# A change to a kernel

A Trainium2 kernel in raw Bass. Each change is traced through the code before it is run; then its result is given, and at the end why.

## The inputs

From the reference program:

~~~python
kernel_name = 'mk_perceiver_d2_seqx_r4_f9fba0'
~~~

The reference program's inputs, by name, type and shape:

~~~text
x: float32 [1, 256, 512]
ctx_2048: float32 [1, 4096, 512]
L0_xattn_Wq: float32 [512, 2048]
L0_xattn_Wk: float32 [512, 2048]
L0_xattn_Wv: float32 [512, 2048]
L0_xattn_Wo: float32 [2048, 512]
L0_attn_W_qkv: float32 [512, 1536]
L0_attn_W_out: float32 [512, 512]
L0_attn_b_out: float32 [512]
L0_ffn_W_up: float32 [512, 512]
L0_ffn_W_down: float32 [512, 512]
L0_ffn_W_gate: float32 [8, 512]
L0_ffn_W_expert: float32 [512, 512]
L1_xattn_W_qkv: float32 [1536, 512]
L1_xattn_W_o: float32 [512, 512]
L1_xattn_beta_q: float32 []
L1_xattn_beta_k: float32 []
L1_xattn_gate: float32 []
L1_xattn_log_tau: float32 []
L1_attn_W_qkv: float32 [512, 1536]
L1_attn_b_qkv: float32 [1536]
L1_attn_W_proj: float32 [512, 512]
L1_attn_b_proj: float32 [512]
L1_ffn_router_w: float32 [64, 512]
L1_ffn_w1: float32 [64, 192, 512]
L1_ffn_v1: float32 [64, 192, 512]
L1_ffn_w2: float32 [64, 192, 512]
~~~

## The kernel

This version passes the check below. Parts that the changes do not touch are left out, as marked.

~~~python
from contextlib import ExitStack
import numpy as np
import concourse.bass as bass
from concourse import mybir
F32 = mybir.dt.float32
F32R = mybir.dt.float32r
BF16 = mybir.dt.bfloat16
U32 = mybir.dt.uint32
ALU = mybir.AluOpType
ACT = mybir.ActivationFunctionType
AX = mybir.AxisListType
P = 128
T, D = 256, 512
TT, DT = T // P, D // P
NKV = 4096
KVT = NKV // P
# ... lines 17 to 20 left out
SH, SHD = 16, 32
# ... lines 22 to 32 left out
def matmuls(e, dst, terms):
    for n, (lhs, rhs) in enumerate(terms):
        last = e.matmul(dst, lhs, rhs, start=(n == 0), stop=(n == len(terms) - 1))
    return last
def three_pass(pairs):
    return [t for (lh, ll), (rh, rl) in pairs for t in ((lh, rh), (ll, rh), (lh, rl))]
class Steps:
    def __init__(self, sem):
        self.sem, self.count = sem, 0
    def done(self, instruction):
        self.count += 1
        instruction.then_inc(self.sem, 1)
    def wait(self, e):
        e.wait_ge(self.sem, self.count)
def build(nc, a, out):
    ctx = ExitStack()
    with ctx:
        def sems(names):
            return [ctx.enter_context(nc.semaphore(n)) for n in names.split()]
        def sb(name, shape, dt=F32, scope=ctx):
            return scope.enter_context(nc.sbuf_tensor(name, shape, dt))
# ... lines 54 to 61 left out
        xT = sb("xT", [P, DT, T])
# ... lines 63 to 71 left out
        banks = [ctx.enter_context(nc.psum_tensor(f"bank{i}", [P, 512], F32)) for i in range(6)]
        twin = ctx.enter_context(nc.psum_tensor("bank67", [P, 1024], F32))
        consts_set, = sems("consts_set")
        ln_var, ln_rstd, ln_xn, ln_turned, ln_xT, vector_step = sems("ln_var ln_rstd ln_xn ln_turned ln_xT vector_step")
        own = Steps(vector_step)
# ... lines 77 to 84 left out
        def norm_stats(e, n, i):
            own.done(e.bn_stats(stats[:, i, :], x[:, i, :]))
            own.wait(e)
            own.done(e.bn_aggr(meanvar[:, i, :], stats[:, i, :]))
            own.wait(e)
            e.tensor_scalar(vareps[:, i:i + 1], meanvar[:, i, 1:2], EPS, None, ALU.add).then_inc(ln_var, 1)
# ... lines 91 to 99 left out
        def stay_awake(e, bank, count):
            for _ in range(count):
                e.matmul(bank[:, 0:P], ident[:], ident[:], start=True, stop=True)
# ... lines 103 to 107 left out
        def norm_move(e, n, i, bank):
            e.wait_ge(ln_turned, TT * n + i + 1)
            e.copy(xT[:, :, i * P:(i + 1) * P], bank.rearrange("p (c t) -> p c t", c=4)).then_inc(ln_xT, 1)
# ... lines 111 to 139 left out
        x_in, wqo_in, wk_in, wv_in = sems("x_in wqo_in wk_in wv_in")
        ctx_in = sems("ctx_in0 ctx_in1 ctx_in2 ctx_in3")
        half_in, = sems("half_in")
        spilled = sems("spilled0 spilled1")
        v_in = sems("v_in0 v_in1 v_in2 v_in3")
        wk_rounded, wk_split, wv_rounded, wv_split, ctx_rounded, ctx_split = sems(
            "wk_rounded wk_split wv_rounded wv_split ctx_rounded ctx_split")
        q_projected, q_rounded, q_split, k_projected, k_rounded, k_split = sems(
            "q_projected q_rounded q_split k_projected k_rounded k_split")
        scored, s_stored, max_folded, max_ready, shifted, raised, e_rounded, e_split, e_summed = sems(
            "scored s_stored max_folded max_ready shifted raised e_rounded e_split e_summed")
        v_projected, v_rounded, v_split, weighed = sems("v_projected v_rounded v_split weighed")
        o_moved, sum_folded, sum_ready, sum_inverted, y_projected, x_added = sems(
# ... lines 153 to 193 left out
        def sync_cross(e):
# ... lines 195 to 216 left out
            def spill(u):
                g, kt = divmod(u, KVT)
# ... lines 219 to 262 left out
        def tensor_cross(e):
            def project_q(h):
# ... lines 265 to 271 left out
                matmuls(e, banks[Q_BANK][:, 0:T], [(wq_raw[:, c, :], xT[:, c, :]) for c in range(DT)]).then_inc(q_projected, 1)
# ... lines 273 to 288 left out
            def scores(h, j):
                n = h * NCH + j
                hi, lo, _ = k_place(n)
                e.wait_ge(k_split, n + 1)
                if j == 0:
                    e.wait_ge(q_split, h + 1)
                if n:
                    e.wait_ge(s_stored, n)
                for i in range(CT):
                    kk = slice(i * P, (i + 1) * P)
                    t = matmuls(e, twin[:, i * T:(i + 1) * T], three_pass([((hi[:, kk], lo[:, kk]), (q_hi[:], q_lo[:]))]))
                t.then_inc(scored, 1)
            def project_v(u):
                g, kt = divmod(u, KVT)
# ... lines 303 to 399 left out
        def scalar_cross(e):
            def round_wk(h):
# ... lines 402 to 404 left out
                e.copy(wk_hi[:], wk_raw[:]).then_inc(wk_rounded, 1)
            def round_wv(g, c=0):
                raw, hi, _, sem, value, _ = wv_piece(g, c)
# ... lines 408 to 410 left out
                e.copy(hi, raw).then_inc(wv_rounded, 1)
# ... lines 412 to 416 left out
            def round_ctx(j):
                b, value = landing[j]
                for n, cs in enumerate(CTX_HALVES if j == 0 else (slice(0, DT),)):
# ... lines 420 to 423 left out
                    e.copy(cT_hi[:, j, cs], ctx_raw[b][:, cs]).then_inc(ctx_rounded, 1)
            def round_k(h, j):
                n = h * NCH + j
                hi, _, b = k_place(n)
# ... lines 428 to 430 left out
                e.copy(hi[:], banks[b][:]).then_inc(k_rounded, 1)
            def store_scores(h, j):
# ... lines 433 to 443 left out
                e.copy(S[:, j * CT:(j + 1) * CT, :].rearrange("p a t -> p (a t)"), twin[:]).then_inc(s_stored, 1)
# ... lines 445 to 449 left out
            def round_e(h, j):
# ... lines 451 to 456 left out
                e.copy(e_place(n)[0][:], S[:, j * CT:(j + 1) * CT, :]).then_inc(e_rounded, 1)
            def round_v(u):
# ... lines 459 to 462 left out
                e.copy(place_of[:, :, 0, :].bitcast(F32R), banks[b][:].rearrange("p (q d) -> p q d", q=HPQ)).then_inc(v_rounded, 1)
            def move_o(h):
# ... lines 465 to 467 left out
                e.copy(oT[:], banks[O_BANK][:, 0:T]).then_inc(o_moved, 1)
# ... lines 469 to 548 left out
            e.copy(esum_t[:], banks[SUM_BANK][:, 0:T]).then_inc(sum_folded, 1)
        def vector_cross(e):
# ... lines 551 to 553 left out
            def split_wv(g, c=0):
                raw, hi, lo, _, _, count = wv_piece(g, c)
                e.wait_ge(wv_rounded, count)
                e.tensor_tensor(lo, raw, hi.bitcast(F32), ALU.subtract).then_inc(wv_split, 1)
# ... lines 558 to 567 left out
            def split_k(h, j):
                n = h * NCH + j
                hi, lo, b = k_place(n)
                e.wait_ge(k_rounded, n + 1)
                e.tensor_tensor(lo[:], banks[b][:], hi[:].bitcast(F32), ALU.subtract).then_inc(k_split, 1)
            def keep_max(h, j):
# ... lines 574 to 580 left out
                else:
                    for two in (Sj[:, 0:2], Sj[:, 2:4]):
                        own.wait(e)
                        own.done(e.tensor_tensor(mx[:], mx[:], two, ALU.max))
                if j == NCH - 1:
                    own.wait(e)
# ... lines 587 to 595 left out
            def sum_e(h, j):
# ... lines 597 to 599 left out
                if j == 0:
                    if h:
                        e.wait_ge(sum_folded, h)
                    e.tensor_tensor(esum[:], Sj[:, 0:2], Sj[:, 2:4], ALU.add).then_inc(e_summed, 1)
                else:
                    for m, two in enumerate((Sj[:, 0:2], Sj[:, 2:4])):
                        e.wait_ge(e_summed, summed(h, j - 1) + m)
                        e.tensor_tensor(esum[:], esum[:], two, ALU.add).then_inc(e_summed, 1)
            def split_e(h, j):
                n = h * NCH + j
                Sj = S[:, j * CT:(j + 1) * CT, :]
                hi, lo = e_place(n)
                e.wait_ge(e_rounded, n + 1)
                e.tensor_tensor(lo[:], Sj, hi[:].bitcast(F32), ALU.subtract).then_inc(e_split, 1)
# ... lines 614 to 618 left out
            def fold_sum(h):
# ... lines 620 to 622 left out
                e.tensor_reduce(esum_t[:], esum[:].rearrange("p a t -> p t a"), AX.X, ALU.add).then_inc(sum_folded, 1)
            def invert_sum(h):
# ... lines 625 to 627 left out
                e.reciprocal(small[:, 0:TT], banks[O_BANK][:, T:T + TT]).then_inc(sum_inverted, 1)
            def add_tile(h, i):
                e.wait_ge(y_projected, h + 1)
                e.wait_ge(sum_inverted, h + 1)
                e.scalar_tensor_tensor(x[:, i, :], banks[Y_BANKS[i]][:], small[:, i:i + 1], x[:, i, :],
                                       ALU.mult, ALU.add).then_inc(x_added, 1)
# ... lines 634 to 734 left out
            own.done(e.tensor_scalar(ones_r[:], ident[:], 0.0, 1.0, ALU.mult, ALU.add))
            fold_sum(h - 1)
            keep_max(h, NCH - 1)
            own.wait(e)
# ... lines 739 to 755 left out
        def gpsimd_cross(e):
            def load_v(n):
# ... lines 758 to 763 left out
                elif n - TAIL in (2, 3):
                    e.wait_ge(scored, NH)
                    e.wait_ge(k_projected, NH)
                elif n > TAIL + 1:
                    e.wait_ge(weighed, n - 3)
                elif late >= 2:
# ... lines 770 to 781 left out
            for h in range(XH):
                for j in range(NCH):
# ... lines 784 to 788 left out
                    elif n == LATE * NCH:
                        load_v(n)
                        load_v(n + 1)
                    elif n < TAIL:
                        load_v(n + 1)
                    elif n == TAIL:
                        for ahead in (1, 2, 3):
                            load_v(n + ahead)
                    elif n + 3 < NH:
# ... lines 798 to 801 left out
        SHG = P // SHD
        RING = 2 * SHG
        def att_memory(tag):
            return place(
                WORK, (f"{tag}w_qkv", [P, 3, DT, D], F32), (f"{tag}w_out", [P, DT, D], F32), (f"{tag}b_out", [P, D], F32),
                (f"{tag}b_qk", [P, 8], F32), (f"{tag}b_v", [P, D], F32), (f"{tag}xn", [P, TT, D], F32),
                (f"{tag}qkT", [P, 8, T], F32), (f"{tag}v", [P, TT, D], F32), (f"{tag}q8", [P, 4, T], BF16), (f"{tag}k8", [P, 4, T], BF16),
                (f"{tag}v8", [P, TT, D], F32), (f"{tag}eT", [P, RING, TT * T], F32), (f"{tag}inv", [P, T], F32),
                (f"{tag}mx", [P, 2, TT, SHG], F32), (f"{tag}rest", [P, TT, SHG], F32), (f"{tag}sc", [P, 32], F32))
        att_mem = (att_memory("l0_"), att_memory("l1_"))
        w_gate, w_router = place(WORK + 82 * KB, ("w_gate", [P, DT, NE0], F32), ("w_router", [P, DT, E], F32))
        negs, negsT, ones_bf, ident_bf, ones_32 = place(
            WORK + 82 * KB + 4 * (DT * NE0 + DT * E), ("negs", [P, 2, TT, P], BF16), ("negsT", [P, 2, T], BF16),
            ("ones_bf", [P, P], BF16), ("ident_bf", [P, P], BF16), ("ones_32", [P, SHD], F32))
        att_w_in = sems("att_wq_in att_wk_in att_wv_in")
        att_wout_in, att_b_in = sems("att_wout_in att_b_in")
        ATT_B, ATT_W = (16, 64), (16, 48)
# ... lines 819 to 832 stand in the diff
            w = att_mem[k][0]
# ... lines 834 to 840 stand in the diff
        def project_values(e, k, i):
# ... lines 842 to 848 stand in the diff
                e.memset(ones_bf[:], 1.0).then_inc(consts_set, 1)
                e.memset(ones_32[:], 1.0).then_inc(consts_set, 1)
                e.wait_ge(consts_set, IDENT_SET)
                e.tensor_copy(ident_bf[:], ident[:]).then_inc(consts_set, 1)
        def sync_attention(e, k):
            w, w_out, b_out, b_qk, b_v = att_mem[k][:5]
            tag = ("l0_", "l1_")[k]
            for n in range(3):
                if k == 0:
                    e.wait_ge(e_split, NH - NCH + 2 * n + 2)
                else:
                    e.wait_ge(att_w_in[n], 32)
                    e.wait_ge(p_turns, NCH * (n // 2 + 1))
                e.dma_start(w[:, n], a[tag + "wqkv"][:, :, n * D:(n + 1) * D]).then_inc(att_w_in[n], 16)
            if k == 0:
                e.wait_ge(e_split, NH)
            e.dma_start(w_out[:], a[tag + "wout"]).then_inc(att_wout_in, 16)
            if k == 0:
                e.wait_ge(x_added, CROSS_DONE)
            e.dma_start(b_out[:], a[tag + "bout"].partition_broadcast(P)).then_inc(att_b_in, 16)
            if k == 1:
                e.dma_start(b_qk[:], a["l1_bqk"]).then_inc(att_b_in, 16)
                e.dma_start(b_v[:], a["l1_bv"].partition_broadcast(P)).then_inc(att_b_in, 16)
        def tensor_attention(e, k):
            w, w_out, _, _, _, xn, qkT, v, q8, k8, v8, eT, _, _, _, _ = att_mem[k]
            qs, ks, vs = (q8, k8, v8) if k == 0 else (qkT[:, 0:4, :], qkT[:, 4:8, :], v)
            base = SH * k
            def scores(f, heads):
                if heads[0]:
                    e.wait_ge(as_max, base + SHG * f + 1)
                elif f:
                    e.wait_ge(as_max, base + SHG * f)
                for n in range(TT):
                    for r in heads:
                        rows = head_rows(r)
                        t = e.matmul(row_bank(r)[:, n * T:(n + 1) * T], qs[rows, f, n * P:(n + 1) * P], ks[rows, f, :], start=True, stop=True)
                t.then_inc(as_done, 1)
# ... lines 886 to 892 stand in the diff
                t.then_inc(as_turned, 1)
            def scores_turned(f):
# ... lines 895 to 900 stand in the diff
                        e.matmul(turned_bank(r)[:, kt * T:(kt + 1) * T], ks[rows, f, kt * P:(kt + 1) * P], qs[rows, f, :],
                                 start=True, stop=False)
                    for r in range(SHG):
                        three = slice(SHD * r, SHD * r + 3)
                        t = e.matmul(turned_bank(r)[:, kt * T:(kt + 1) * T], ones_bf[three, :], negsT[three, f % 2, :],
# ... lines 906 to 929 stand in the diff
                stay_awake(e, banks[3], 2)
                project_values(e, k, 0)
                norm_turn(e, 1, 1, xn, banks[1])
                e.wait_ge(ln_xT, TT * 2)
                project_qk(e, k, range(8), 0, T)
# ... lines 935 to 970 stand in the diff
        def scalar_attention(e, k):
            _, _, _, b_qk, _, _, qkT, v, _, _, _, eT, _, _, _, sc = att_mem[k]
            tensors = (qkT[:, 0:4, :], qkT[:, 4:8, :], v[:])
            def scale_to_e4m3(n):
                t = tensors[n]
                m = att_mags(k)[n % 2].rearrange("p (a b) -> p a b", a=t.shape[1])
                e.wait_ge(quant_scaled, n + 1)
                if n == 2:
                    e.wait_ge(quant_done, 1)
                e.activation(m, t, ACT.Copy, scale=sc[:, 22 + n:23 + n]).then_inc(quant_mag, 1)
# ... lines 981 to 992 stand in the diff
                if f >= 2:
                    e.wait_ge(as_doneT, 4 * k + f - 1)
                e.copy(negsT[:, f % 2, :], turned_bank(0)[:, 0:T]).then_inc(as_moved, 1)
            def raise_head(f, r):
                h = SHG * f + r
                if r == 0:
                    e.wait_ge(as_doneT, 4 * k + f + 1)
                    if f >= 2:
                        e.wait_ge(as_weighed, 4 * k + f - 1)
                if k == 0 and h == RING - 2:
                    e.wait_ge(quant_done, 3)
                e.activation(eT[:, h % RING, :], turned_bank(r), ACT.Exp,
                             scale=sc[:, 9:10] if k == 0 else A_SCALE).then_inc(as_raised, 1)
            if k == 0:
                for i in range(TT):
                    norm_move(e, 1, i, banks[i][:])
# ... lines 1009 to 1029 stand in the diff
            _, _, b_out, _, b_v, xn, qkT, v, q8, k8, v8, _, inv, mx, rest, sc = att_mem[k]
            tensors = (qkT[:, 0:4, :], qkT[:, 4:8, :], v[:])
            def largest(n):
                if n < 2:
                    e.wait_ge(qk_moved, 2 * n + 2)
                else:
                    e.wait_ge(av_moved, TT)
                e.tensor_reduce(sc[:, 10 + n:11 + n], tensors[n], AX.XY, ALU.max, apply_absolute_value=True).then_inc(mag_found, 1)
            def scales(n):
                e.wait_ge(mag_max, n + 1)
                own.done(e.tensor_scalar(sc[:, 3 + n:4 + n], sc[:, n:n + 1], 1.0 / 448.0, None, ALU.mult))
                own.wait(e)
                own.done(e.reciprocal(sc[:, 6 + n:7 + n], sc[:, 3 + n:4 + n]))
                own.wait(e)
                e.tensor_scalar(sc[:, 22 + n:23 + n], sc[:, 6 + n:7 + n], 2.0 ** 20, None, ALU.mult).then_inc(quant_scaled, 1)
            def round_to_e4m3(n, o):
                t = tensors[n]
                m = att_mags(k)[n % 2].rearrange("p (a b) -> p a b", a=t.shape[1])
                e.wait_ge(quant_mag, n + 1)
                own.done(e.tensor_scalar(m.bitcast(U32), m.bitcast(U32), 0x7F800000, 0x00400000,
                                         ALU.bitwise_and, ALU.bitwise_or))
                e.wait_ge(quant_val, n + 1)
                own.wait(e)
                own.done(e.scalar_tensor_tensor(t, m, 1.5 * 2.0 ** 14, t, ALU.max, ALU.add))
                own.wait(e)
                e.scalar_tensor_tensor(o, m, 1.5 * 2.0 ** 14, t, ALU.max, ALU.subtract).then_inc(quant_done, 1)
            def maxima(f, heads):
                e.wait_ge(as_done, 2 * (4 * k + f) + (2 if heads[0] else 1))
                if f >= 2 and not heads[0]:
                    e.wait_ge(as_negs, 4 * k + f - 1)
                for r in heads:
                    e.tensor_reduce(mx[:, f % 2, :, r], row_bank(r).rearrange("p (n t) -> p n t", n=TT), AX.X, ALU.max).then_inc(as_max, 1)
            def split_maxima(f):
                parts = negs[:, f % 2].rearrange("p n (r c) -> p n r c", c=SHD)
                if f >= 2:
                    e.wait_ge(as_turned, 4 * k + f - 1)
                e.wait_ge(as_max, SH * k + SHG * (f + 1))
                own.done(e.tensor_scalar(parts[:, :, :, 0], mx[:, f % 2], -1.0, None, ALU.mult))
                own.wait(e)
                own.done(e.scalar_tensor_tensor(rest[:], mx[:, f % 2], -1.0, parts[:, :, :, 0], ALU.mult, ALU.subtract))
                own.wait(e)
                own.done(e.tensor_copy(parts[:, :, :, 1], rest[:]))
# ... lines 1072 to 1082 stand in the diff
                round_to_e4m3(0, q8[:])
                largest(1)
                scales(1)
                own.done(e.tensor_tensor(sc[:, 9:10], sc[:, 3:4], sc[:, 4:5], ALU.mult))
                own.wait(e)
                own.done(e.tensor_scalar(sc[:, 9:10], sc[:, 9:10], A_SCALE, None, ALU.mult))
                round_to_e4m3(1, k8[:])
# ... lines 1090 to 1126 stand in the diff
        def gpsimd_quantise(e):
            sc = att_mem[0][-1]
            for n in range(3):
                e.wait_ge(mag_found, n + 1)
                e.partition_all_reduce(sc[:, n:n + 1], sc[:, 10 + n:11 + n], P, bass.bass_isa.ReduceOp.max).then_inc(mag_max, 1)
        w_up, w_down, w_exp, _, hT, xn3, g3 = place(
            WORK, ("w_up", [P, DT, D], F32), ("w_down", [P, DT, D], F32), ("w_exp", [P, DT, D], F32),
            ("gap_wout", [P, DT * D + 2 * D + 8], F32),
            ("hT", [P, DT, T], F32), ("xn3", [P, TT, D], F32), ("g3", [P, 64], F32))
        landed = {"w_up": (wk_in, 16 * XH + 16), "w_down": (wv_in, 16 * 2 * QUADS), "w_exp": (wqo_in, 16 * len(qo_order) + 16),
                  "w_gate": (x_in, 32), "w_q4": (att_w_in[0], 32), "w_o4": (att_w_in[1], 32), "scalars": (att_w_in[2], 32),
                  "router": (x_in, 48)}
        up_ready, up_moved, gate_ready, gate_best, gate_neg, gate_raised = sems(
            "up_ready up_moved gate_ready gate_best gate_neg gate_raised")
        exp_ready, exp_added, down_ready, ffn_added = sems("exp_ready exp_added down_ready ffn_added")
        def sync_ffn(e):
            e.wait_ge(av_projected, TT)
# ... lines 1144 to 1148 left out
        def tensor_ffn(e):
            def gate(i):
# ... lines 1151 to 1153 left out
                matmuls(e, banks[2][:, 0:NE0], [(xT[:, c, i * P:(i + 1) * P], w_gate[:, c, :]) for c in range(DT)]).then_inc(gate_ready, 1)
            def expert(i):
                e.wait_ge(*landed["w_exp"])
                matmuls(e, banks[EXP_BANKS[i]][:], [(xT[:, c, i * P:(i + 1) * P], w_exp[:, c, :]) for c in range(DT)]).then_inc(exp_ready, 1)
# ... lines 1158 to 1163 left out
            stay_awake(e, banks[4], 2)
# ... lines 1165 to 1168 left out
            stay_awake(e, banks[4], 2)
            e.wait_ge(ln_xT, TT * 3)
            e.wait_ge(*landed["w_up"])
            for f in range(DT):
                t = matmuls(e, banks[f // 2][:, f % 2 * T:(f % 2 + 1) * T],
                            [(w_up[:, c, f * P:(f + 1) * P], xT[:, c, :]) for c in range(DT)])
# ... lines 1175 to 1181 left out
        def scalar_ffn(e):
            def weights(i):
                o = 32 * i
                e.wait_ge(gate_neg, i + 1)
                e.activation(g3[:, o + 10:o + 12], g3[:, o:o + 2], ACT.Exp, bias=g3[:, o + 8:o + 9],
# ... lines 1187 to 1194 left out
        def vector_ffn(e):
            def weights(i):
# ... lines 1197 to 1202 left out
                own.done(e.reciprocal(g3[:, o + 13:o + 14], g3[:, o + 12:o + 13]))
                own.wait(e)
                own.done(e.tensor_scalar(g3[:, o + 14:o + 16], g3[:, o + 10:o + 12], g3[:, o + 13:o + 14], None, ALU.mult))
                own.wait(e)
                own.done(e.tensor_reduce(g3[:, o + 16:o + 17], g3[:, o + 14:o + 16], AX.X, ALU.add))
                own.wait(e)
            def add_expert(i):
                e.wait_ge(exp_ready, i + 1)
                e.scalar_tensor_tensor(x[:, i, :], banks[EXP_BANKS[i]][:], g3[:, 32 * i + 16:32 * i + 17], x[:, i, :],
                                       ALU.mult, ALU.add).then_inc(exp_added, 1)
            def add_shared(i):
                e.wait_ge(down_ready, i + 1)
                e.wait_ge(exp_added, i + 1)
                e.tensor_tensor(x[:, i, :], banks[4][:], x[:, i, :], ALU.add).then_inc(ffn_added, 1)
# ... lines 1217 to 1227 left out
        S1, ex4, cand, w_o4, qT_hi, qT_lo, sc4, w_q4, xn4, av = place(
            WORK, ("S1", [P, TT, NKV], F32), ("ex4", [P, NKV], F32), ("cand", [P, TT, CH], F32), ("w_o4", [P, DT, D], F32),
            ("qT_hi", [P, DT, T], F32R), ("qT_lo", [P, DT, T], F32R), ("sc4", [P, 64], F32),
            ("w_q4", [P, DT, D], F32), ("xn4", [P, TT, D], F32), ("av", [P, TT, D], F32))
        whole, = place(WORK + 4 * (TT * NKV + NKV + TT * CH + DT * D + 2 * DT * T + 64), ("whole", [P, NKV], F32))
        ctx_nat, = place(0, ("ctx_nat", [P, KVT, D], F32))
        pT, = place(64 * KB, ("pT", [P, KVT, T], F32))
        NAT_IN = [max(value for b, value in [*landing.values(), (3, 0)] if b == n) + 32 for n in range(4)]
        coef_raised, coef_ready, q4_projected, q4_rounded, q4_split = sems(
            "coef_raised coef_ready q4_projected q4_rounded q4_split")
        m_scored, m_stored, m_kept, best_max = sems("m_scored m_stored m_kept best_max")
        over_found, over_all, threshold_set, full_done0, full_done1 = sems(
            "over_found over_all threshold_set full_done0 full_done1")
        full_done = (full_done0, full_done1)
        p_raised, p_kept, p_inverted, p_turns, p_moved = sems("p_raised p_kept p_inverted p_turns p_moved")
        m_weighed, av_ready, av_turned, av_back, m_out, mem_added = sems("m_weighed av_ready av_turned av_back m_out mem_added")
# ... lines 1244 to 1250 left out
        def col4(lo, hi=None):
            return sc4[:, lo:(hi or lo + 1)]
        def best(i, lo, hi=None):
            return sc4[:, 16 + 16 * i + lo:16 + 16 * i + (hi or lo + 1)]
# ... lines 1255 to 1261 left out
        def q4_bank(f):
            return twin[:, f * T:(f + 1) * T]
        def av_bank(i):
            return twin[:, i * D:(i + 1) * D]
        def sync_memory(e):
            e.wait_ge(att_added, TT)
# ... lines 1268 to 1273 left out
        def tensor_memory(e):
# ... lines 1275 to 1295 left out
            def weigh_chunk(i, n):
# ... lines 1297 to 1301 left out
                for kt in range(CT * n, CT * (n + 1)):
                    t = e.matmul(banks[4 + i][:], pT[:, kt, i * P:(i + 1) * P], ctx_nat[:, kt, :], start=(kt == 0), stop=(kt == KVT - 1))
                if n == NCH - 1:
                    t.then_inc(m_weighed, 1)
            def turn_av(i):
                e.wait_ge(av_ready, i + 1)
                for c in range(DT):
                    t = e.transpose(av_bank(i)[:, c * P:(c + 1) * P], av[:, i, c * P:(c + 1) * P], ident[:])
                t.then_inc(av_turned, 1)
            def project_out(i):
                e.wait_ge(av_back, i + 1)
                e.wait_ge(*landed["w_o4"])
                matmuls(e, banks[4 + i][:], [(xT[:, c, i * P:(i + 1) * P], w_o4[:, c, :]) for c in range(DT)]).then_inc(m_out, 1)
            def project_q4(i):
# ... lines 1316 to 1318 left out
                for f in range(DT):
                    t = matmuls(e, q4_bank(f)[:, tok], [(w_q4[:, c, f * P:(f + 1) * P], xT[:, c, tok]) for c in range(DT)])
# ... lines 1321 to 1347 left out
        def scalar_memory(e):
# ... lines 1349 to 1354 left out
            def exponentials4(i, n):
# ... lines 1356 to 1359 left out
                e.activation(ex4[:, quarter(n)], S1[:, i, quarter(n)], ACT.Exp, bias=best(i, 8)).then_inc(p_raised, 1)
# ... lines 1361 to 1367 left out
            def av_tile(i):
                e.wait_ge(av_turned, i + 1)
                e.copy(xT[:, :, i * P:(i + 1) * P], av_bank(i).rearrange("p (c t) -> p c t", c=DT)).then_inc(av_back, 1)
            def round_q4(i):
                tok = slice(i * P, (i + 1) * P)
                e.wait_ge(q4_projected, i + 1)
                e.copy(qT_hi[:, :, tok], twin[:].rearrange("p (f t) -> p f t", f=DT)[:, :, tok]).then_inc(q4_rounded, 1)
# ... lines 1375 to 1398 left out
        def vector_memory(e):
# ... lines 1400 to 1427 left out
            def best_of_tile(i):
                e.wait_ge(m_kept, NCH * (i + 1))
                own.done(e.tensor_reduce(best(i, 10), cand[:, i, :].rearrange("p (n k) -> p n k", k=8)[:, :, 7], AX.X, ALU.max))
                for r in range(ROUNDS):
                    own.wait(e)
                    own.done(e.max(best(i, 0, 8), cand[:, i, :]))
                    own.wait(e)
# ... lines 1435 to 1442 left out
                own.wait(e)
                own.done(e.tensor_copy(flags[0:1, i:i + 1], best(i, 12)[0:1, :]))
                own.wait(e)
# ... lines 1446 to 1448 left out
            def mask_tile(i):
# ... lines 1450 to 1454 left out
                own.done(e.tensor_reduce(best(i, 14), sums4[:, i, :], AX.X, ALU.add))
                own.wait(e)
                e.reciprocal(best(i, 15), best(i, 14)).then_inc(p_inverted, 1)
            def av_tile(i):
# ... lines 1459 to 1462 left out
                e.tensor_tensor(x[:, i, :], banks[4 + i][:], x[:, i, :], ALU.add).then_inc(mem_added, 1)
# ... lines 1464 to 1473 left out
        def find_coefficient(e):
            e.wait_ge(coef_raised, 1)
            own.done(e.tensor_scalar(col4(6), col4(4), 1.0, None, ALU.add))
            own.wait(e)
            own.done(e.reciprocal(col4(7), col4(6)))
            own.wait(e)
            own.done(e.tensor_scalar(col4(8), col4(7), -1.0, 1.0, ALU.mult, ALU.add))
            own.wait(e)
            own.done(e.tensor_tensor(col4(9), col4(8), col4(1), ALU.mult))
            own.wait(e)
            own.done(e.scalar_tensor_tensor(col4(10), col4(7), col4(0), col4(9), ALU.mult, ALU.add))
            own.wait(e)
            own.done(e.tensor_scalar(col4(11), col4(10), float(D) ** -0.5, None, ALU.mult))
            own.wait(e)
# ... lines 1488 to 1497 left out
        WPP = W2 + 3 * D
        REST = FF - P
        ring = place(0, *[(f"w{i}", [P, WPP], F32) for i in range(N_RING)])
        (xn6, xn_hi, xn_lo, logit, raised6, left, mask, gate_w, gate_parts, slot, slotT, slot_all, sel, xg, sa, h, hidT, gs, y_hi, y_lo, selT, y, sc6,
         low, ones_m, slot_row, slot_col, slot_row_i, slot_col_i) = place(
            WORK, ("xn6", [P, TT, D], F32), ("xn_hi", [P, TT, D], F32R), ("xn_lo", [P, TT, D], F32R),
# ... lines 1504 to 1507 left out
            ("y_hi", [P, 2, D], F32R), ("y_lo", [P, 2, D], F32R), ("selT", [P, 2, T], F32R),
            ("y", [P, TT, D], F32), ("sc6", [P, TT, 32], F32),
            ("low", [P, P], F32), ("ones_m", [P, P], F32), ("slot_row", [P, CAP], F32), ("slot_col", [P, 1], F32),
            ("slot_row_i", [P, CAP], mybir.dt.int32), ("slot_col_i", [P, 1], mybir.dt.int32))
        moe_in = sems(" ".join(f"moe_in{n}" for n in range(N_RING)))
        slots_out, slots_in, y_out = sems("slots_out slots_in y_out")
        xn_rounded, xn_split, routed, logits_moved, route_best, route_raised, route_masked = sems(
            "xn_rounded xn_split routed logits_moved route_best route_raised route_masked")
        ranked, slot_made, slot_turned, slot_moved, route_gate = sems("ranked slot_made slot_turned slot_moved route_gate")
        sel_made, gathered, xg_moved, gates_found, gates_moved = sems("sel_made gathered xg_moved gates_found gates_moved")
        hid_up, hid_silu, hid_made, hid_turned, hid_moved, hid_down = sems("hid_up hid_silu hid_made hid_turned hid_moved hid_down")
        y_rounded, y_split, selT_made, spread, y_added = sems("y_rounded y_split selT_made spread y_added")
# ... lines 1520 to 1522 left out
        TURN_B, GATHER_B = twin[:, 0:D], twin[:, D:2 * D]
        halves = (slice(0, P // 2), slice(P // 2, P))
        def route(i, lo, hi=None):
            return sc6[:, i, lo:(hi or lo + 1)]
        def gather_bank(g, c):
            return GATHER_B if g or c == 0 else banks[(3, 4, 5)[c - 1]][:]
        def gpsimd_slots(e):
# ... lines 1530 to 1532 left out
            e.affine_select(out=low[:], in_=low[:], compare_op=ALU.is_gt, fill=0.0, base=0,
                            pattern=[[1, P]], channel_multiplier=-1).then_inc(consts_set, 1)
            e.iota(slot_row_i[:], pattern=[[1, CAP]], base=1, channel_multiplier=0).then_inc(consts_set, 1)
            for n, rows in enumerate(halves):
                e.wait_ge(consts_set, MASKS_SET + n + 1)
                e.iota(slot_col_i[rows], pattern=[[0, 1]], base=1, channel_multiplier=1).then_inc(consts_set, 1)
# ... lines 1539 to 1564 left out
        def tensor_moe(e):
# ... lines 1566 to 1609 left out
            def down(p):
                w2 = ring[p % N_RING]
                e.wait_ge(hid_moved, p + 1)
                if p >= 2:
                    e.wait_ge(y_split, p - 1)
                for s, rows in enumerate(halves):
                    e.matmul(banks[Y_BANK[p % 2]][rows], hidT[:, p % 2, rows], w2[:, W2 + s * D:W2 + (s + 1) * D], start=True, stop=False)
                e.matmul(banks[Y_BANK[p % 2]][:], hidT[:, p % 2, P:2 * P], w2[:, W2 + 2 * D:], start=False, stop=True).then_inc(hid_down, 1)
            def spread_out(p):
                e.wait_ge(y_split, p + 1)
                e.wait_ge(selT_made, p + 1)
                for i in range(TT):
                    for part in (y_hi, y_lo):
                        t = e.matmul(banks[OUT_BANKS[i]][:], selT[:, p % 2, i * P:(i + 1) * P], part[:, p % 2, :],
                                     start=(p == 0 and part is y_hi), stop=(p == PAIRS - 1 and part is y_lo))
# ... lines 1625 to 1631 stand in the diff
                matmuls(e, banks[2 + i][:, 0:E],
                        [(xT[:, c, i * P:(i + 1) * P], w_router[:, c, :]) for c in range(DT)]).then_inc(routed, 1)
            e.wait_ge(consts_set, MASKS_SET)
            stay_awake(e, banks[0], 5)
            e.wait_ge(route_masked, 1)
            e.matmul(banks[0][:, 0:E], low[:], mask[:, 0, :], start=True, stop=True)
            matmuls(e, banks[0][:, E:2 * E], [(ones_m[:], mask[:, 0, :]), (low[:], mask[:, 1, :])]).then_inc(ranked, 1)
            stay_awake(e, GATHER_B, 7)
            e.wait_ge(slot_made, 1)
            for i in range(TT):
                t = e.transpose(TURN_B[0:E, i * P:(i + 1) * P], slot[:, i, :], ident[:])
            t.then_inc(slot_turned, 1)
            for c in range(DT):
# ... lines 1645 to 1660 left out
        def scalar_moe(e):
            def move_xg(g, c):
# ... lines 1663 to 1665 left out
                e.copy(xg[:, g % 2, c, :], gather_bank(g, c)).then_inc(xg_moved, 1)
            def round_y(p):
# ... lines 1668 to 1670 left out
                e.copy(y_hi[:, p % 2, :], banks[Y_BANK[p % 2]][:]).then_inc(y_rounded, 1)
            for i in range(TT):
                norm_move(e, 5, i, banks[i][:])
                e.wait_ge(routed, i + 1)
                e.copy(logit[:, i, :], banks[2 + i][:, 0:E]).then_inc(logits_moved, 1)
                if i == 0:
                    e.wait_ge(ln_xn, TT * 6)
                    e.copy(xn_hi[:], xn6[:]).then_inc(xn_rounded, 1)
            for i in range(TT):
                e.wait_ge(route_best, i + 1)
                e.activation(raised6[:, i, :], logit[:, i, :], ACT.Exp, bias=route(i, 0)).then_inc(route_raised, 1)
# ... lines 1682 to 1694 left out
        def vector_moe(e):
# ... lines 1696 to 1704 left out
            def move_gates(g):
# ... lines 1706 to 1708 left out
                for s, rows in enumerate(halves):
                    e.tensor_reduce(gs[rows, g % 2, :], TURN_B[rows, 2 * P + s:2 * P + 4 * GROUP:2].rearrange("p (n k) -> p n k", k=2),
                                    AX.X, ALU.add).then_inc(gates_moved, 1)
# ... lines 1712 to 1751 left out
            own.wait(e)
# ... lines 1753 to 1755 left out
            own.wait(e)
# ... lines 1757 to 1759 left out
            e.scalar_tensor_tensor(slot[:].rearrange("p i n -> p (i n)"), banks[0][:, 0:TT * E], 1.0,
                                   mask[:].rearrange("p i n -> p (i n)"), ALU.add, ALU.mult).then_inc(slot_made, 1)
# ... lines 1762 to 1766 left out
            for i in range(TT):
# ... lines 1768 to 1770 left out
                own.wait(e)
                own.done(e.reciprocal(route(i, 2), route(i, 1)))
                own.wait(e)
# ... lines 1774 to 1776 left out
                own.wait(e)
# ... lines 1778 to 1794 left out
            for i in range(TT):
                e.tensor_tensor(y[:, i, :], banks[OUT_BANKS[i]][:], x[:, i, :], ALU.add).then_inc(y_added, 1)
# ... lines 1797 to 1882 left out
~~~

## The check

Each version is built for the chip and then run in the instruction-level simulator with its race detector on. The run must end, and the outputs must be finite and agree with the reference within bounds. A version can fail by a data race, a semaphore race, a deadlock, NaN or inf, wrong values, a read of memory that it has not written, or a refusal by the build. The simulator fills memory that was never written with NaN and refuses most reads of bytes that still belong to an earlier tile. The race detector takes semaphore waits and drains, with what follows from them, as order. Queue order serves between TensorE's matmuls and transposes, except in the row-tile case below; on another engine it does not order a compute instruction's write after an earlier compute instruction's read, whatever the distance. It also counts as data races, when nothing orders them, two engines on one PSUM bank and 32-partition quadrant, reads included; two matmuls from different row tiles of one tiling mode into one bank and quadrant; and two Pool instructions in which different Q7 cores both read or both write the same 16 partitions, the cores being counted from each operand's start partition. A wait on an engine's compute instruction covers its earlier compute instructions. Most reads of SBUF or PSUM bytes last written under another tensor's name are refused, padding included.

## Change 1, to the kernel above

~~~diff
--- before.py
+++ after.py
@@ -819,14 +819,24 @@
         qk_projected, qk_moved, av_projected, av_moved = sems("qk_projected qk_moved av_projected av_moved")
         mag_found, mag_max, quant_scaled, quant_mag, quant_val, quant_done = sems(
             "mag_found mag_max quant_scaled quant_mag quant_val quant_done")
-        as_done, as_max, as_negs, as_turned, as_moved, as_doneT, as_raised, as_weighed, ao_moved = sems(
-            "as_done as_max as_negs as_turned as_moved as_doneT as_raised as_weighed ao_moved")
+        as_done, as_max, as_negs, as_turned, as_moved, as_doneT, as_raised, as_summed, as_weighed, ao_moved = sems(
+            "as_done as_max as_negs as_turned as_moved as_doneT as_raised as_summed as_weighed ao_moved")
         att_out, att_added = sems("att_out att_added")
         W_BANK = twin[:, D:2 * D]
         def row_bank(r):
             return banks[r % 3][:]
         def turned_bank(r):
             return banks[3 + r][:] if r < 3 else twin[:, 0:D]
+        def sum_bank(f):
+            return W_BANK[:, T:2 * T] if f < 2 else banks[(0, 5)[f - 2]][:, 0:T]
+        def value_bank(f):
+            return W_BANK[:, 0:T] if f < 3 else banks[4][:, 0:T]
+        def qk_bank(k, n):
+            return banks[n][:] if k == 0 or n in (0, 2) else (banks[3][:], twin[:, 0:D])[n // 2]
+        def v_bank(k, i):
+            return banks[4 + i][:] if k == 0 or i == 0 else W_BANK
+        OUT_OF = (banks[2], banks[1])
+        QK_ORDER = ((1, 3, 5, 7), (1, 5, 3, 7))
         def head_rows(r):
             return slice(SHD * r, SHD * (r + 1))
         def project_qk(e, k, features, lo, hi):
@@ -834,7 +844,7 @@
             for f in features:
                 if f % 4 == 0:
                     e.wait_ge(att_w_in[f // 4], ATT_W[k])
-                t = matmuls(e, banks[f // 2][:, f % 2 * T + lo:f % 2 * T + hi],
+                t = matmuls(e, qk_bank(k, f // 2)[:, f % 2 * T + lo:f % 2 * T + hi],
                             [(w[:, f // 4, c, f % 4 * P:(f % 4 + 1) * P], xT[:, c, lo:hi]) for c in range(DT)])
                 if f % 2 and hi == T:
                     t.then_inc(qk_projected, 1)
@@ -842,7 +852,7 @@
             w = att_mem[k][0]
             e.wait_ge(att_w_in[2], ATT_W[k])
             e.wait_ge(ln_xT, TT * (1 if k == 0 else 4) + i + 1)
-            matmuls(e, banks[4 + i][:], [(xT[:, c, i * P:(i + 1) * P], w[:, 2, c, :]) for c in range(DT)]).then_inc(av_projected, 1)
+            matmuls(e, v_bank(k, i), [(xT[:, c, i * P:(i + 1) * P], w[:, 2, c, :]) for c in range(DT)]).then_inc(av_projected, 1)
         def gpsimd_attention(e, k):
             e.memset(negs[:], 0.0).then_inc(consts_set, 1)
             if k == 0:
@@ -886,7 +896,10 @@
             def turn_maxima(f):
                 if f:
                     e.wait_ge(as_raised, base + SHG * (f - 1) + 1)
-                stay_awake(e, turned_bank(0), 6)
+                elif k:
+                    e.wait_ge(qk_moved, 4 * k + 3)
+                if k == 0 and f < 3:
+                    stay_awake(e, turned_bank(0), 4)
                 e.wait_ge(as_negs, 4 * k + f + 1)
                 for n in range(TT):
                     t = e.matmul(turned_bank(0)[:, n * P:(n + 1) * P], negs[:, f % 2, n, :], ident_bf[:], start=True, stop=True)
@@ -895,6 +908,8 @@
                 e.wait_ge(as_moved, 4 * k + f + 1)
                 if f:
                     e.wait_ge(as_raised, base + SHG * f)
+                elif k:
+                    e.wait_ge(qk_moved, 4 * (k + 1))
                 for kt in range(TT):
                     for r in range(SHG):
                         rows = head_rows(r)
@@ -906,24 +921,34 @@
                                      start=False, stop=True)
                 t.then_inc(as_doneT, 1)
             def weigh_group(f):
-                if f:
-                    e.wait_ge(ao_moved, 4 * k + f)
-                if f in (0, 3):
-                    stay_awake(e, W_BANK, 8)
                 e.wait_ge(as_raised, base + SHG * (f + 1))
                 if f == 0:
                     if k == 0:
                         e.wait_ge(quant_done, 3)
                     else:
                         e.wait_ge(av_moved, TT * (k + 1))
-                for part in range(2):
-                    for kt in range(TT):
-                        for r in range(SHG):
-                            h = SHG * f + r
-                            lhs = vs[:, kt, h * SHD:(h + 1) * SHD] if part == 0 else ones_32[:]
-                            t = e.matmul(W_BANK[head_rows(r), part * T:(part + 1) * T], lhs, eT[:, h % RING, kt * T:(kt + 1) * T],
-                                         start=(kt == 0), stop=(kt == TT - 1))
+                if f == 1:
+                    e.wait_ge(ao_moved, 4 * k + 1)
+                if f == 2:
+                    e.wait_ge(as_max, base + SH)
+                for kt in range(TT):
+                    for r in range(SHG):
+                        t = e.matmul(sum_bank(f)[head_rows(r)], ones_32[:], eT[:, (SHG * f + r) % RING, kt * T:(kt + 1) * T],
+                                     start=(kt == 0), stop=(kt == TT - 1))
+                t.then_inc(as_summed, 1)
+                if f == 2:
+                    e.wait_ge(ao_moved, 4 * k + 2)
+                for kt in range(TT):
+                    for r in range(SHG):
+                        h = SHG * f + r
+                        t = e.matmul(value_bank(f)[head_rows(r)], vs[:, kt, h * SHD:(h + 1) * SHD], eT[:, h % RING, kt * T:(kt + 1) * T],
+                                     start=(kt == 0), stop=(kt == TT - 1))
                 t.then_inc(as_weighed, 1)
+            def project_out(i, c):
+                e.wait_ge(ao_moved, 4 * k + c + 1)
+                t = e.matmul(OUT_OF[i][:], xT[:, c, i * P:(i + 1) * P], w_out[:, c, :], start=(c == 0), stop=(c == DT - 1))
+                if c == DT - 1:
+                    t.then_inc(att_out, 1)
             if k == 0:
                 stay_awake(e, banks[0], 12)
                 norm_turn(e, 1, 0, xn, banks[0])
@@ -935,36 +960,48 @@
                 project_values(e, k, 1)
             else:
                 norm_turn(e, 4, 1, xn, av_bank(1))
-                stay_awake(e, av_bank(0), 2)
+                stay_awake(e, banks[1], 2)
                 e.wait_ge(ln_xT, TT * 5)
-                project_qk(e, k, range(8), P, T)
-                project_values(e, k, 1)
+                project_qk(e, k, (0, 1, 4, 5, 2, 3), P, T)
             e.wait_ge(consts_set, ATT_SET[k])
             if k == 0:
+                stay_awake(e, W_BANK, 30)
                 e.wait_ge(quant_done, 2)
+                scores(0, (0, 1, 2))
+                scores(0, (3,))
+                e.wait_ge(av_moved, TT)
             else:
-                e.wait_ge(qk_moved, 4 * (k + 1))
-            scores(0, (0, 1, 2))
-            stay_awake(e, W_BANK, 4)
-            scores(0, (3,))
-            e.wait_ge(av_moved, TT * (k + 1))
+                e.wait_ge(qk_moved, 4 * k + 2)
+                scores(0, (0, 1, 2))
+                project_qk(e, k, (6,), P, T)
+                scores(0, (3,))
+                project_qk(e, k, (7,), P, T)
             for f in range(4):
-                if f == 0:
-                    stay_awake(e, W_BANK, 4)
                 if f + 1 < 4:
+                    if f + 1 == 2 and k:
+                        e.wait_ge(qk_moved, 4 * (k + 1))
                     scores(f + 1, (0, 1, 2))
+                else:
+                    e.wait_ge(as_max, base + SH)
+                    e.wait_ge(att_wout_in, 16 * (k + 1))
+                    project_out(0, 0)
                 turn_maxima(f)
+                if f == 3:
+                    project_out(1, 0)
+                scores_turned(f)
+                if f + 1 < 4:
+                    scores(f + 1, (3,))
+                if f == 0 and k:
+                    project_values(e, k, 1)
                 if f:
                     weigh_group(f - 1)
-                if f + 1 < 4:
-                    scores(f + 1, (3,))
-                scores_turned(f)
             weigh_group(3)
-            stay_awake(e, banks[2], 8)
-            e.wait_ge(ao_moved, 4 * (k + 1))
-            e.wait_ge(att_wout_in, 16 * (k + 1))
-            for i in range(TT):
-                matmuls(e, banks[2 + i][:], [(xT[:, c, i * P:(i + 1) * P], w_out[:, c, :]) for c in range(DT)]).then_inc(att_out, 1)
+            project_out(0, 1)
+            project_out(1, 1)
+            project_out(0, 2)
+            project_out(0, 3)
+            project_out(1, 2)
+            project_out(1, 3)
         def att_mags(k):
             xn, eT = att_mem[k][5], att_mem[k][11]
             return eT[:, RING - 2:RING, :].rearrange("p a b -> p (a b)"), xn[:].rearrange("p i d -> p (i d)")
@@ -981,12 +1018,12 @@
                 e.wait_ge(quant_mag, n + 1)
                 e.activation(t, t, ACT.Copy, scale=sc[:, 6 + n:7 + n]).then_inc(quant_val, 1)
             def move_qk(f):
-                e.wait_ge(qk_projected, 4 * k + f // 2 + 1)
+                e.wait_ge(qk_projected, 4 * k + QK_ORDER[k].index(f) + 1)
                 if k == 0:
-                    t = e.copy(qkT[:, f - 1:f + 1, :].rearrange("p a t -> p (a t)"), banks[f // 2][:])
+                    t = e.copy(qkT[:, f - 1:f + 1, :].rearrange("p a t -> p (a t)"), qk_bank(k, f // 2))
                 else:
                     for g in (f - 1, f):
-                        t = e.activation(qkT[:, g, :], banks[f // 2][:, (g % 2) * T:(g % 2 + 1) * T], ACT.Identity, bias=b_qk[:, g:g + 1])
+                        t = e.activation(qkT[:, g, :], qk_bank(k, f // 2)[:, (g % 2) * T:(g % 2 + 1) * T], ACT.Identity, bias=b_qk[:, g:g + 1])
                 t.then_inc(qk_moved, 1)
             def move_maxima(f):
                 e.wait_ge(as_turned, 4 * k + f + 1)
@@ -1009,21 +1046,20 @@
             else:
                 norm_move(e, 4, 1, av_bank(1))
                 e.wait_ge(att_b_in, ATT_B[1])
-            for f in (1, 3):
+            for f in QK_ORDER[k][0:2]:
                 move_qk(f)
             if k == 0:
                 scale_to_e4m3(0)
-            for f in (5, 7):
+            for f in QK_ORDER[k][2:4]:
                 move_qk(f)
             if k == 0:
                 scale_to_e4m3(1)
                 for i in range(TT):
                     e.wait_ge(av_projected, i + 1)
-                    e.copy(v[:, i, :], banks[4 + i][:]).then_inc(av_moved, 1)
+                    e.copy(v[:, i, :], v_bank(k, i)).then_inc(av_moved, 1)
+                scale_to_e4m3(2)
             for f in range(4):
                 move_maxima(f)
-                if f == 0 and k == 0:
-                    scale_to_e4m3(2)
                 for r in range(SHG):
                     raise_head(f, r)
         def vector_attention(e, k):
@@ -1072,11 +1108,19 @@
                 own.wait(e)
                 e.tensor_tensor(parts[:, :, :, 2], rest[:], parts[:, :, :, 1], ALU.subtract).then_inc(as_negs, 1)
             def normalise(f):
+                e.wait_ge(as_summed, 4 * k + f + 1)
+                if f < 2:
+                    e.wait_ge(as_weighed, 4 * k + f + 1)
+                if f:
+                    e.wait_ge(ao_moved, 4 * k + f)
+                own.done(e.reciprocal(inv[:], sum_bank(f)))
+                own.wait(e)
                 e.wait_ge(as_weighed, 4 * k + f + 1)
-                own.done(e.reciprocal(inv[:], W_BANK[:, T:2 * T]))
-                own.wait(e)
-                e.scalar_tensor_tensor(xT[:, f, :], W_BANK[:, 0:T], sc[:, 5:6] if k == 0 else 1.0, inv[:],
+                e.scalar_tensor_tensor(xT[:, f, :], value_bank(f), sc[:, 5:6] if k == 0 else 1.0, inv[:],
                                        ALU.mult, ALU.mult).then_inc(ao_moved, 1)
+            def add_v_bias(i):
+                e.wait_ge(av_projected, TT * k + i + 1)
+                e.tensor_tensor(v[:, i, :], v_bank(k, i), b_v[:], ALU.add).then_inc(av_moved, 1)
             if k == 0:
                 largest(0)
                 scales(0)
@@ -1090,37 +1134,38 @@
                 largest(2)
             else:
                 e.wait_ge(att_b_in, ATT_B[1])
-                for i in range(TT):
-                    e.wait_ge(av_projected, TT * k + i + 1)
-                    e.tensor_tensor(v[:, i, :], banks[4 + i][:], b_v[:], ALU.add).then_inc(av_moved, 1)
+                add_v_bias(0)
             e.wait_ge(consts_set, ATT_SET[k])
             maxima(0, (0, 1, 2))
-            maxima(0, (3,))
-            split_maxima(0)
             if k == 0:
                 scales(2)
                 own.wait(e)
                 own.done(e.tensor_scalar(sc[:, 5:6], sc[:, 5:6], -1.0, None, ALU.mult))
+            maxima(0, (3,))
+            split_maxima(0)
             for f in range(1, 4):
+                if f == 3:
+                    normalise(0)
                 maxima(f, (0, 1, 2))
-                if f >= 2:
-                    normalise(f - 2)
+                if f == 1 and k == 0:
+                    round_to_e4m3(2, v8[:])
                 maxima(f, (3,))
                 split_maxima(f)
-                if f == 1 and k == 0:
-                    round_to_e4m3(2, v8[:])
+                if f == 1 and k:
+                    add_v_bias(1)
+            normalise(1)
+            if k == 0:
+                e.wait_ge(att_b_in, ATT_B[0])
+            for i in range(TT):
+                own.done(e.tensor_tensor(x[:, i, :], x[:, i, :], b_out[:], ALU.add))
             normalise(2)
             normalise(3)
-            if k == 0:
-                e.wait_ge(att_b_in, ATT_B[0])
-            for i in range(TT):
-                own.done(e.tensor_tensor(x[:, i, :], x[:, i, :], b_out[:], ALU.add))
             own.wait(e)
             n_norm, xn_next = ((2, xn3), (5, xn6))[k]
             for i in range(TT):
                 n = TT * k + i
                 e.wait_ge(att_out, n + 1)
-                e.tensor_tensor(x[:, i, :], banks[2 + i][:], x[:, i, :], ALU.add).then_inc(att_added, 1)
+                e.tensor_tensor(x[:, i, :], OUT_OF[i][:], x[:, i, :], ALU.add).then_inc(att_added, 1)
                 e.wait_ge(att_added, n + 1)
                 norm_stats(e, n_norm, i)
                 norm_apply(e, n_norm, i, xn_next)
@@ -1625,7 +1670,7 @@
                 t.then_inc(spread, 1)
             e.wait_ge(*landed["router"])
             for i in range(TT):
-                stay_awake(e, banks[i], 2 + 8 * i)
+                stay_awake(e, banks[5], 2 + 8 * i)
                 norm_turn(e, 5, i, xn6, banks[i])
                 stay_awake(e, banks[4], 2)
                 e.wait_ge(ln_xT, TT * 5 + i + 1)
~~~

### Trace

1. Hunks in diff order.
 - Names: adds semaphore `as_summed`; adds `sum_bank`, `value_bank`, `qk_bank`, `v_bank`, `OUT_OF`, `QK_ORDER`.
 - `project_qk` and `project_values` write through the new bank functions.
 - `turn_maxima` has fewer warm-ups and a `qk_moved` wait for k=1. `scores_turned` gains a `qk_moved` wait.
 - `weigh_group` does sums first, then values, with fewer `ao_moved` waits. `project_out(i, c)` splits the output projection.
 - The tensor main loop is reordered: `scores(f+1, (3,))` follows `scores_turned(f)`, and `weigh_group(f-1)` comes last.
 - Scalar: `move_qk` order, v copy source, and `scale_to_e4m3(2)` moved before `move_maxima(0)`.
 - Vector: `normalise` rewritten, `add_v_bias` split, `scales(2)`, `round_to_e4m3(2)` and the `b_out` add moved, final add from `OUT_OF`.
 - MoE: warm-up goes to `banks[5]`.

2. Bank map. Rows of scores: banks 0, 1, 2, with head 3 in bank 0. Turned: banks 3, 4, 5, 6. `W_BANK` is bank 7. Sums: bank 7 columns 256:512 for f=0,1, bank 0 for f=2, bank 5 for f=3. Values: bank 7 columns 0:256 for f<3, bank 4 for f=3. Output: tile 0 in bank 2, tile 1 in bank 1. Layer-1 QK pairs: n=0 bank 0, n=1 bank 3, n=2 bank 2, n=3 bank 6. Layer-1 v: bank 4 and bank 7.

3. Does the layer-1 move order match the projection order? The tensor queue emits features 0,1,4,5,2,3 then 6, 7, so `qk_projected` rises on 1, 5, 3, 7. `QK_ORDER[1]` is (1,5,3,7). For f=3 the scalar waits 4+2+1=7, the third increment. They match. The `att_w_in` waits still fall on f=0 and f=4.

4. Layer-1 `scores(0, (0,1,2))` after `qk_moved` 6: moves of 1 and 5 have freed banks 0 and 2 and filled qkT 0,1,4,5. Bank 1 carried only warm-up. Scores(1) needs qkT 1 and 5, also present. Scores(2) waits for 8. Turned group 0 writes bank 3 after `qk_moved` 7, the third move, and bank 6 after 8. Banks 4 and 5: `add_v_bias(0)` reads bank 4 on Vector before `maxima(0)`, and the tensor's `as_negs` wait of 5 covers it.

5. Would a warm-up destroy a half-written QK bank? Columns 0:P of all pairs are projected inside `tensor_memory`, and bank 6 now holds n=3's half. The old `stay_awake(e, av_bank(0), 2)` would hit it; the line is now `banks[1]`, which holds nothing. `norm_turn(e, 4, 1, xn, av_bank(1))` uses bank 7. The caller in `tensor_memory` is left out.

6. Bank 7 as `v_bank(1,1)`: its last reader is `norm_move(4,1)`, ordered by `ln_xT` 10. Vector reads it in `add_v_bias(1)` for `av_moved` 4, which `weigh_group(0)` awaits before its first write there. xT is read by this late projection; `normalise(0)` overwrites xT[:,0] only after `as_weighed`, later in the tensor queue.

7. Layer 0, Q quantisation and v. Is there a cycle through `scale_to_e4m3(2)`? Scalar waits `quant_scaled` 3, given after `maxima(0,(0,1,2))`, which needs `as_done` 1, which needs `quant_done` 2, finished from earlier scalar work. `mag_found` 3 comes from `largest(2)` earlier. `round_to_e4m3(2)` sits after `maxima(1,(0,1,2))`, `as_done` 3; tensor issues that with `as_max` 4. Then `raise_head` h=6 waits `quant_done` 3, before eT slots 6,7 are reused. No cycle.

8. Main loop by hand, k=1 (base 16).
 - f=0: scores(1) waits `as_max` 20; turn waits `as_negs` 5; turned; scores(1,(3,)) waits 21; values.
 - f=1: scores(2) waits 24; turn waits `as_raised` 17; turned waits 20; scores(2,(3,)); weigh 0.
 - f=2: scores(3) waits 28; scores(3,(3,)) waits 29, which Vector gives after `normalise(0)`, whose `as_weighed` 5 came in f=1. Weigh 1 waits `ao_moved` 5, already due.
 - f=3: waits `as_max` 32, projects c=0; turned waits `as_raised` 28; scalar group 2 needs `as_weighed` 5. Weigh 2 values wait `ao_moved` 6, given by `normalise(1)` on `as_weighed` 6. Group 3 raising needs 6.
 Every wait is met by earlier work. k=0 has the same shape.

9. Sharing bank 7 between sum and value: the sum group finishes kt=0,1 in all quadrants before the values' `start`. A start clears bits, not data, on trn2, as the Trainium skill's PSUM page states, so the sums stay. For f<2, `normalise` waits `as_weighed` before reading, so the tensor is not writing bank 7. For f=2, Vector reads bank 0 while bank 7 is written; for f=3, bank 5 while bank 4 is written. Different banks. Weigh 3 starts after `as_raised` base+16, so banks 4 and 5 have no Exp reader left.

10. Output accumulators in banks 2 and 1 stay open over several other matmuls. `as_max` base+16 freed banks 0 to 2. Between c=0 and c=3 nothing starts in banks 1 or 2: turned uses 3 to 6, weigh 2 uses 0 and 7, weigh 3 uses 5 and 4, and warm-up at f=3 is off. Starts elsewhere cannot clear their bits. The same wait orders row tile 2 or 1 against the full-array matmul.

11. `inv` reuse: the reciprocal waits `ao_moved` 4k+f before overwriting, closing the write after read. `own.wait` orders its reader. `sc[:, 5:6]` is negated early and later own waits cover it. The `b_out` adds write x, and the `own.wait` after `normalise(3)` covers them. For k=0 the `ATT_B[0]` wait precedes. `rest` in `split_maxima` is overwritten after an own wait on a later instruction, which covers the earlier reader.

12. After attention, Vector reads bank 1 for tile 1 where it used to read bank 3. In MoE the old warm-up on `banks[i]` would have met that read; now it is bank 5, last read by `normalise(3)`, which the tensor's `ao_moved` 4k+4 wait covers. `norm_turn(5,1)` into bank 1 comes after `ln_xn` of tile 1, later than the add. Router bank 2 follows `ln_xT`. In the FFN, the printed warm-ups use bank 4, already read; up-projection in banks 0 and 1 waits `ln_xT` 6. Lines 1158 to 1168 are partly left out, and their banks cannot be checked.

13. Legality: DVE reads one PSUM operand per instruction in `normalise`, `add_v_bias` and the final add. Outputs of 32 rows start at 0/32/64/96. Semaphores grow by one.

14. Weighing: no fault follows from the printed lines. The riskiest new access is the layer-1 QK projection in banks 3 and 6 under the turned scores, closed by `e.wait_ge(qk_moved, 4 * k + 3)` and `e.wait_ge(qk_moved, 4 * (k + 1))`. What remains is a hidden FFN or memory-phase access to bank 1 or 6, which would be a race. The forecast is a pass.

Verdict before the run: it passes the check (chance of passing: 80 in 100).

### Result

The version passed the check. It also gave the right result on a Trainium2 chip.

## Why change 1 passed

A near version failed with a data race:

~~~text
RaceCondition: Single-core race (core 0)
WRITE(l0_inv) without proper synchronization with prior op READ(l0_inv) which is DVE instruction #1187, but this WRITE is only synchronized with DVE instructions through #1186.
[cut]
~~~

From that version to this one:

~~~diff
--- before.py
+++ after.py
@@ -1112,4 +1112,6 @@
                 if f < 2:
                     e.wait_ge(as_weighed, 4 * k + f + 1)
+                if f:
+                    e.wait_ge(ao_moved, 4 * k + f)
                 own.done(e.reciprocal(inv[:], sum_bank(f)))
                 own.wait(e)
~~~

It holds. The tightest new spot is the single buffer `inv`, rewritten by each `normalise(f)`.

The old code reached its reciprocal only after `as_weighed`, and `weigh_group(f)` had first waited `ao_moved` at 4k+f. The tensor queue thus ordered the earlier read of `inv`.

The change moves the reciprocal forward. For f=2 and 3 it waits, apart from the two added lines, only on `as_summed`, and the sums are issued without waiting for `ao_moved` 4k+f. `weigh_group(2)` waits `ao_moved` 4k+2 only after its sums, and group 3 never waits 4k+3 before them. For f=1 the tensor wait on 4k+1 still serves. The lines `if f: e.wait_ge(ao_moved, 4 * k + f)` restore the order, since the `scalar_tensor_tensor` that reads `inv` increments `ao_moved`.

Without them the near version stopped: a write of `l0_inv` was ordered only through DVE #1186, while the reader was #1187. #1186 is likely the reciprocal covered by `own.wait`. The message does not name f: f=2 (reader in `normalise(1)`) is likely, being first, and f=3 has the same gap.

The deciding rule is the stated check: on a non-Tensor engine, queue order does not order a compute instruction's write after an earlier compute instruction's read. Whether the near version would harm a chip is not run.

The trace in hindsight. The forecast was right. The deciding step is 11: it names the wait on `ao_moved` 4k+f as closing the write after read on `inv`, though it does not say that the f=2 and f=3 sums lack that order on the tensor side. Step 14 put the riskiest access in the layer-1 QK banks instead; those waits do hold.



Step 5 rests on left-out lines for what `tensor_memory` projects, and step 12 for `norm_turn` and the FFN banks. The passing run settles both doubts for the simulator: no hidden access to banks 1 or 6 collided. The chip run gave the right result.

To carry over. When an operation on VectorE is moved ahead of a semaphore wait to start earlier, list what that wait also ordered through the other engine, above all the write after read on a single scratch buffer reused by each iteration.
